# A change to a kernel

A Trainium2 kernel in Tile for eight cores. Each change is traced through the code before it is run; then its result is given, and at the end why.

## The inputs

From the reference program:

~~~python
kernel_name = 'mk_adj_preln_d2_adj_128_7e5ce6'
_drawn_inputs = setup_float32
def setup_float32(seed: int = 0):
    np.random.seed(seed)
    _w = jnp.asarray
    def _rec_inputs():
        import jax
        import jax.numpy as jnp
        _gk = jax.random.key(0)
        x = -0.000929 + 1 * jax.random.normal(jax.random.fold_in(_gk, 1), (3327, 128), jnp.float32)
        _w = (1.0 + jnp.arange(3327, dtype=jnp.float32)) ** -0.5
        _w = _w / _w.mean()
        _pij = jnp.clip(0.00120228 * _w[:, None] * _w[None, :], 0.0, 1.0)
        _a = jax.random.uniform(jax.random.fold_in(_gk, 2), (3327, 3327)) < _pij
        _a = jnp.logical_or(_a, jnp.eye(3327, dtype=bool))
        _af = _a.astype(jnp.float32)
        _af = _af * jax.random.uniform(jax.random.fold_in(_gk, 3), (3327, 3327), jnp.float32, 0.05, 1)
        adj = _af
        return x, adj
    x, adj = _rec_inputs()
    def _L0_gnn_setup():
        import jax, jax.numpy as jnp
        import numpy as np
        N = 8192
        F = 128
        key = jax.random.key(0)
        k1, k2, k3 = jax.random.split(key, 3)
        x = jax.random.normal(k1, (N, F), dtype=jnp.float32)
        adj = jax.random.uniform(k2, (N, N), dtype=jnp.float32)
        limit = float(np.sqrt(6.0 / (F + F)))
        weight = jax.random.uniform(k3, (F, F), dtype=jnp.float32, minval=-limit, maxval=limit)
        return {'x': x, 'adj': adj, 'weight': weight}
    _L0_gnn_all = _L0_gnn_setup()
    _L0_gnn_in = {k: v for k, v in _L0_gnn_all.items() if k in ('weight', )}
    del _L0_gnn_all
    def _L1_gnn_setup():
        import jax, jax.numpy as jnp
        import numpy as np
        N = 1024
        D = 128
        H = 8
        key = jax.random.key(0)
        ks = jax.random.split(key, 7)
        s = (D * H) ** (-0.5)
        return {'x': jax.random.normal(ks[0], (N, D), dtype=jnp.float32), 'spatial_encoding': jax.random.normal(ks[1], (N, N), dtype=jnp.float32), 'edge_encoding': jax.random.normal(ks[2], (N, N), dtype=jnp.float32), 'Wq': jax.random.normal(ks[3], (D * H, D), dtype=jnp.float32) * s, 'Wk': jax.random.normal(ks[4], (D * H, D), dtype=jnp.float32) * s, 'Wv': jax.random.normal(ks[5], (D * H, D), dtype=jnp.float32) * s, 'Wo': jax.random.normal(ks[6], (D, D * H), dtype=jnp.float32) * s}
    _L1_gnn_all = _L1_gnn_setup()
    _L1_gnn_in = {k: v for k, v in _L1_gnn_all.items() if k in ('Wq', 'Wk', 'Wv', 'Wo', )}
    del _L1_gnn_all
    return {
        "x": x,
        "adj": adj,
        "L0_gnn_weight": _L0_gnn_in["weight"],
        "L1_gnn_Wq": _L1_gnn_in["Wq"],
        "L1_gnn_Wk": _L1_gnn_in["Wk"],
        "L1_gnn_Wv": _L1_gnn_in["Wv"],
        "L1_gnn_Wo": _L1_gnn_in["Wo"],
    }
def setup_float32(seed=0):
    import zlib
    import numpy as np
    out = dict(_drawn_inputs(seed))
    spreads = {}
    factors = {'L1_gnn_Wq': 8.0, 'L1_gnn_Wk': 8.0, 'L1_gnn_Wv': 6.345, 'L1_gnn_Wo': 8.0}
    for name, (base, spread) in spreads.items():
        noise = np.random.default_rng([zlib.crc32(name.encode()), seed]).standard_normal(out[name].shape)
        drawn = base * np.exp(spread * noise) if base else spread * noise
        out[name] = jnp.asarray(drawn.astype(out[name].dtype))
    for name, factor in factors.items():
        out[name] = (out[name] * factor).astype(out[name].dtype)
    return out
def setup_inputs():
    return {k: jnp.asarray(v).astype(jnp.bfloat16) for k, v in setup_float32(0).items()}
~~~

## The kernel

This version passes the check below.

~~~python
from contextlib import ExitStack
import concourse.bass as bass
from concourse import mybir
from concourse.masks import make_identity
AF = mybir.ActivationFunctionType
ALU = mybir.AluOpType
AX = mybir.AxisListType
BF = mybir.dt.bfloat16
F32 = mybir.dt.float32
I32 = mybir.dt.int32
ET = mybir.EngineType
PSUM = bass.MemoryType.PSUM
N = 3327
NP = 3328
T = 26
HD = 16
SC = 128.0 ** -0.5
GROUPS = [list(range(8))]
LX = 3568
PIECES = [1, 1, 1, 1, 2, 2, 3, 3, 4, 4, 4]
S_MAX = 30.0
L_LO, L_HI = 1e-6, 1e8
def input_shard_spec():
    return {}
def rows(t):
    return 128 if t < T - 1 else 127
def kernel(tc, ins, outs):
    nc = tc.nc
    x, adj, w0 = ins["x"], ins["adj"], ins["L0_gnn_weight"]
    wq, wk, wv, wo = (ins["L1_gnn_W" + c] for c in "qkvo")
    out = outs[0]
    pid = nc.partition_id()
    row_m = pid * 416
    row_l = nc.s_assert_within(pid * 416 + 415 - (pid + 1) // 8, 0, N - 1)
    row_x = nc.s_assert_within(pid * 416 - (pid + 7) // 8, 0, N - 1)
    starts = [sum(PIECES[:k]) for k in range(len(PIECES))]
    e_dram = [nc.dram_tensor("e_dram%d" % k, [n, 128, NP], BF) for k, n in enumerate(PIECES)]
    def e_of(t):
        k = max(k for k in range(len(PIECES)) if starts[k] <= t)
        return e_dram[k][t - starts[k]]
    ctx = ExitStack()
    with ctx:
        const = ctx.enter_context(tc.tile_pool(name="const", bufs=1))
        ident = const.tile([128, 128], BF, name="ident")
        make_identity(nc, ident[:])
        identf = const.tile([128, 128], F32, name="identf")
        make_identity(nc, identf[:])
        epsc = const.tile([128, 1], F32, name="epsc")
        nc.vector.memset(epsc[:], -0.5)
        hmask = const.tile([128, HD], F32, name="hmask")
        nmask = const.tile([128, 1], F32, name="nmask")
        iz = const.tile([128, 384], BF, name="iz")
        izv = const.tile([128, 272], BF, name="izv")
        izo = const.tile([128, 272], BF, name="izo")
        qT = const.tile([128, LX], BF, name="qT")
        kT = const.tile([128, LX], BF, name="kT")
        gq = const.tile([128, 27, HD, 8], BF, name="gq")
        gk = const.tile([128, 27, HD, 8], BF, name="gk")
        gv = const.tile([128, 8, 417], BF, name="gv")
        wvT = const.tile([128, 8, 128], BF, name="wvT")
        xT = const.tile([128, 417], BF, name="xT")
        vsb = const.tile([128, HD, T, 9], BF, name="vsb")
        wot = const.tile([128, 8, 128], BF, name="wot")
        ohat = const.tile([128, 8, 417], BF, name="ohat")
        oT = const.tile([128, 417], BF, name="oT")
        xx = const.tile([105, 4, 128], F32, name="xx")
        esb = const.tile([128, T, 416], BF, name="esb")
        ex = const.tile([104, 8, 128], BF, name="ex")
        okc = const.tile([128, 3], F32, name="okc")
        flag = const.tile([1, 1], I32, name="flag")
        ep = ctx.enter_context(tc.tile_pool(name="ep", bufs=4))
        e_tiles = {}
        def load_e(pr, t):
            e = ep.tile([128, NP], BF, name="e")
            nc.sync.dma_start(e[0:rows(t), :], e_of(t)[0:rows(t), :])
            e_tiles[pr, t] = e
        with tc.tile_pool(name="p0", bufs=1) as p0, tc.tile_pool(name="p0w", bufs=2) as p0w, \
                tc.tile_pool(name="ps0", bufs=6, space=PSUM) as ps0, \
                tc.tile_pool(name="ps1", bufs=1, space=PSUM) as ps1, \
                tc.manual_schedule(engines={ET.PE, ET.Activation, ET.DVE, ET.Pool, ET.SP}):
            adjw = p0.tile([105, 4, NP], BF, name="adjw")
            for k in range(4):
                nc.vector.memset(adjw[:, k, N:NP], 0.0)
            xw = p0.tile([105, 4, 128], BF, name="xw")
            nc.scalar.dma_start(xw[0:103], x[bass.ds(row_m, 412), :].rearrange("(p k) f -> p k f", k=4))
            for k in range(4):
                nc.sync.dma_start(adjw[0:103, k, 0:N], adj[bass.ds(row_m, 412), :].rearrange("(p k) m -> p k m", k=4)[:, k, :])
            nc.scalar.dma_start(adjw[103:104, 0:3, 0:N], adj[bass.ds(row_m + 412, 3), :].rearrange("(p k) m -> p k m", p=1))
            nc.scalar.dma_start(adjw[103:104, 3:4, 0:N], adj[bass.ds(row_l, 1), :].rearrange("(p k) m -> p k m", p=1))
            nc.gpsimd.dma_start(adjw[104:105, :, 0:N], adj[bass.ds(row_x, 1), :].unsqueeze(1).to_broadcast([1, 4, N]))
            nc.gpsimd.dma_start(xw[103:104, 0:3, :], x[bass.ds(row_m + 412, 3), :].rearrange("(p k) f -> p k f", p=1))
            nc.gpsimd.dma_start(xw[103:104, 3:4, :], x[bass.ds(row_l, 1), :].rearrange("(p k) f -> p k f", p=1))
            nc.gpsimd.dma_start(xw[104:105], x[bass.ds(row_x, 1), :].unsqueeze(1).to_broadcast([1, 4, 128]))
            wn = {}
            for nm, w in (("q", wq), ("k", wk), ("v", wv)):
                wn[nm] = p0.tile([128, 8, 128], BF, name="wn" + nm)
                nc.sync.dma_start(wn[nm][:], w[:, :].rearrange("(b p) f -> p b f", p=128))
            w0s = p0.tile([128, 128], BF, name="w0s")
            nc.sync.dma_start(w0s[:], w0[:, :])
            won = p0.tile([128, 128, 8], BF, name="won")
            nc.sync.dma_start(won[:], wo[:, :].rearrange("c (j h) -> c j h", h=8))
            nc.gpsimd.memset(iz[:], 0.0)
            nc.gpsimd.tensor_copy(iz[:, 128:256], ident[:])
            nc.gpsimd.tensor_copy(izv[:], iz[:, bass.ds(112 - 16 * pid, 272)])
            nc.gpsimd.tensor_copy(izo[:], iz[:, bass.ds(16 * pid, 272)])
            nc.gpsimd.memset(ex[96:104, :, :], 0.0)
            nc.gpsimd.memset(vsb[:, :, :, 8:9], 1.0)
            spin = p0.tile([128, 512], BF, name="spin")
            nc.vector.memset(spin[:], 1.0)
            pw = ps1.tile([128, 512], F32, name="pw", tag="w")
            def warm(n):
                for k in range(n):
                    nc.tensor.matmul(pw[:], lhsT=spin[:, 0:128], rhs=spin[:], start=True, stop=True)
            warm(14)
            nc.vector.tensor_reduce(hmask[:], identf[:].rearrange("p (i h) -> p i h", h=8), AX.X, ALU.add)
            nc.vector.tensor_scalar(nmask[:], identf[:, 127:128], -1.0, 1.0, ALU.mult, ALU.add)
            def pool_rsqrt(dst, src):
                nc.gpsimd.tensor_tensor(dst, src, epsc[0:105, :].to_broadcast([105, 4]), ALU.pow)
            def ln_stats(src):
                st = p0w.tile([105, 4, 6], F32, name="st")
                mv = p0w.tile([105, 4, 2], F32, name="mv")
                rs = p0w.tile([105, 4], F32, name="rs")
                for k in range(4):
                    nc.vector.bn_stats(st[:, k, :], src[:, k, :])
                for k in range(4):
                    nc.vector.bn_aggr(mv[:, k, :], st[:, k, :])
                nc.vector.tensor_scalar_add(mv[:, :, 1], mv[:, :, 1], 1e-5)
                pool_rsqrt(rs[:], mv[:, :, 1])
                return mv, rs
            def ln_apply(dst, src, mv, rs):
                for k in range(4):
                    nc.vector.tensor_scalar(dst[:, k, :], src[:, k, :], mv[:, k, 0:1], rs[:, k:k + 1], ALU.subtract, ALU.mult)
            CD = 1472
            dgp = p0.tile([105, 2, 4], F32, name="dgp")
            junk = p0.tile([105, NP - CD], BF, name="junk")
            adjT = p0.tile([104, 32, 420], BF, name="adjT")
            pas = {}
            def degree(k):
                nc.vector.tensor_reduce(dgp[:, 0, k:k + 1], adjw[:, k, 0:CD], AX.X, ALU.add)
                nc.scalar.activation(junk[:], adjw[:, k, CD:NP], AF.Copy, accum_out=dgp[:, 1, k:k + 1])
            def turn(k, v):
                pa = ps0.tile([104, 8, 106], BF, name="pa", tag="tr")
                for u in range(8):
                    R, j = 2 * v + u // 4, u % 4
                    nc.tensor.transpose(pa[:, u, 0:105], adjw[:, k, 416 * R + j:416 * R + 416:4], ident[0:105, 0:105])
                pas[k, v] = pa
            def keep(k, v, act=False):
                cp = nc.scalar.copy if act else nc.vector.tensor_copy
                cp(adjT[:, 8 * v:8 * v + 8, 105 * k:105 * k + 105], pas[k, v][:, :, 0:105])
            def expand(t2):
                pe = ps0.tile([128, 2, 4, 104], BF, name="pe", tag="tr")
                for t in (t2, t2 + 1):
                    for k in range(4):
                        nc.tensor.transpose(pe[:, t - t2, k, :], adjw[0:104, k, 128 * t:128 * t + 128], ident[0:104, 0:104])
                nc.scalar.activation(esb[:, t2:t2 + 2, :].rearrange("m t (p k) -> m t k p", k=4), pe[:], AF.Exp, scale=2.0)
            def send(k0, k1):
                with tc.collective(replica_groups=GROUPS, shared_outs=[e_dram[k][:, :, :] for k in range(k0, k1)], sems=k1 - k0) as cc:
                    incs = []
                    for kk in range(k0, k1 + 1):
                        if kk < k1:
                            incs.append(sum(cc.remote_dma_broadcast_einops(
                                e_dram[kk][t].rearrange("p (r n) -> p r n", r=8), esb[:, starts[kk] + t, :],
                                remote_sem=cc.sems[kk - k0], repeat="R p n -> S p R n") for t in range(PIECES[kk])))
                        if kk > k0:
                            cc.wait_inc(cc.sems[kk - 1 - k0], incs[kk - 1 - k0], acquire=[e_dram[kk - 1][:, :, :]])
            def degree_scale():
                nc.vector.tensor_add(dinw[:], dgp[:, 0, :], dgp[:, 1, :])
                nc.vector.tensor_scalar_add(dinw[:], dinw[:], 1.0 + 1e-8)
                pool_rsqrt(dinw[:], dinw[:])
            hw = p0.tile([105, 4, 128], BF, name="hw")
            hsw = p0.tile([105, 4, 128], BF, name="hsw")
            dinw = p0.tile([105, 4], F32, name="dinw")
            for k in range(4):
                degree(k)
                if k == 1:
                    mv, rs = ln_stats(xw)
                if k == 3:
                    degree_scale()
                for v in range(4):
                    turn(k, v)
                if k == 2:
                    ln_apply(hw, xw, mv, rs)
                for v in range(4):
                    if (k, v) == (3, 2):
                        for i in range(4):
                            nc.vector.tensor_scalar(hsw[:, i, :], hw[:, i, :], 0.0, dinw[:, i:i + 1], ALU.max, ALU.mult)
                    keep(k, v, v == 1 or (v == 3 and k >= 1))
            hsa = p0.tile([104, 8, 512], BF, name="hsa")
            with tc.collective(replica_groups=GROUPS, shared_outs=[hsa[:]], sems=1) as cc:
                (recv,) = cc.sems
                inc = cc.remote_dma_broadcast_einops(hsa[:], hsw[0:104].rearrange("p k f -> p (k f)"), remote_sem=recv, repeat="R p f -> S p R f")
                cc.wait_inc(recv, inc, acquire=[hsa[:]])
            for t2 in range(0, 2, 2):
                expand(t2)
            send(0, 2)
            wT = {}
            for nm in "qkv":
                pz = ps0.tile([128, 8, 128], BF, name="pz", tag="tr")
                for b in range(8):
                    nc.tensor.transpose(pz[:, b, :], wn[nm][:, b, :], ident[:])
                wT[nm] = wvT if nm == "v" else p0.tile([128, 8, 128], BF, name="wT" + nm)
                nc.vector.tensor_copy(wT[nm][:], pz[:].rearrange("f b q -> f (b q)").rearrange("f (j h) -> f h j", h=8))
            pz = ps0.tile([128, 8, 128], BF, name="pz", tag="tr")
            for h in range(8):
                nc.tensor.transpose(pz[:, h, :], won[:, :, h], ident[:])
            nc.vector.tensor_copy(wot[:], pz[:])
            for t2 in range(2, 10, 2):
                expand(t2)
            pag = ps1.tile([128, 420], F32, name="pag", tag="a")
            for k in range(4):
                nc.tensor.matmul(pag[:, 105 * k:105 * k + 105], lhsT=hsw[:, k, :], rhs=ident[0:105, 0:105],
                                 start=(k == 0), stop=False, skip_group_check=True)
            for u in range(32):
                nc.tensor.matmul(pag[:], lhsT=hsa[:, u // 4, 128 * (u % 4):128 * (u % 4) + 128], rhs=adjT[:, u, :], start=False, stop=(u == 31), skip_group_check=True)
            agT = p0.tile([128, 420], BF, name="agT")
            nc.vector.tensor_copy(agT[:], pag[:])
            po = ps1.tile([105, 4, 128], F32, name="po", tag="a")
            for k in range(4):
                nc.tensor.matmul(po[:, k, :], lhsT=agT[:, 105 * k:105 * k + 105], rhs=w0s[:], start=True, stop=True)
            for k in range(4):
                nc.scalar.activation(xx[:, k, :], po[:, k, :], AF.Relu, scale=dinw[:, k:k + 1])
            for k in range(4):
                nc.vector.tensor_add(xx[:, k, :], xx[:, k, :], xw[:, k, :])
            h2 = p0.tile([105, 4, 128], BF, name="h2")
            mv, rs = ln_stats(xx)
            ln_apply(h2, xx, mv, rs)
            for t2 in range(10, T, 2):
                expand(t2)
            for t in range(2):
                load_e(0, t)
            send(2, len(PIECES))
            warm(3)
            ph = ps1.tile([128, 4, 106], BF, name="ph", tag="a")
            for k in range(4):
                nc.tensor.transpose(ph[:, k, 0:105], h2[:, k, :], ident[0:105, 0:105])
            nc.vector.tensor_scalar_max(xT[:, 1:417].rearrange("f (p k) -> f k p", k=4), ph[:, :, 0:104], 0.0)
            nc.vector.tensor_scalar_max(xT[:, 0:1], ph[:, 0, 104:105], 0.0)
            def project(nm, g, acts):
                pl = ps1.tile([128, 8, HD], F32, name="pl", tag="a")
                for h in range(8):
                    pg = ps0.tile([128, 417], F32, name="pg", tag="tr")
                    nc.tensor.matmul(pg[:], lhsT=wT[nm][:, h, :], rhs=xT[:], start=True, stop=True)
                    cp = nc.scalar.copy if h in acts else nc.vector.tensor_copy
                    cp(g[:, 0:26, :, h].rearrange("j t i -> j i t"), pg[:, 0:416].rearrange("j (i t) -> j i t", i=HD))
                for h in range(8):
                    nc.tensor.matmul(pl[:, h, :], lhsT=wT[nm][:, h, :], rhs=xT[:, 26:417:26], start=True, stop=True)
                nc.vector.tensor_copy(g[:, 26, :, :].rearrange("j i h -> j h i"), pl[:])
            def lay(g, dst, cp):
                for t0 in range(0, 27, 8):
                    n = min(8, 27 - t0)
                    pt = ps0.tile([128, 8, 128], BF, name="pt", tag="tr")
                    for t in range(n):
                        nc.tensor.transpose(pt[:, t, :], g[:, t0 + t, :, :].rearrange("j i h -> j (i h)"), ident[:])
                    cp(dst[:, bass.ds(16 * pid + 128 * t0, 128 * n)], pt[:, 0:n, :].rearrange("p t n -> p (t n)"))
            warm(4)
            project("k", gk, (1, 3, 5, 7))
            project("q", gq, (1, 3, 5))
            lay(gk, kT, nc.scalar.copy)
            lay(gq, qT, nc.vector.tensor_copy)
        NU = 13
        with tc.tile_pool(name="kp", bufs=4) as kp, \
                tc.tile_pool(name="pp", bufs=11) as pp, tc.tile_pool(name="rp", bufs=2) as rp, \
                tc.tile_pool(name="bp", bufs=1) as bp, \
                tc.tile_pool(name="pss", bufs=2, space=PSUM) as pss, \
                tc.tile_pool(name="psa", bufs=1, space=PSUM) as psa, \
                tc.manual_schedule(engines={ET.PE, ET.Activation, ET.DVE, ET.Pool}):
            units = [(h, c) for c in range(6) for h in range(2)] + [None]
            total = T * NU
            LAG = 3
            NG = (total + 2) // 3
            state = {}
            big = bp.tile([128, 2, 3, 9 * HD], F32, name="big")
            okp = bp.tile([128, 2, 3], F32, name="okp")
            bad = bp.tile([128, 2, 2, T], F32, name="bad")
            def emit_qk(pr, g):
                kz = state["kz", pr]
                us = [(u // NU, u % NU) for u in range(3 * g, min(3 * g + 3, total))]
                s = pss.tile([128, 3, 512], F32, name="s")
                for j, (t, u) in enumerate(us):
                    for h in range(2):
                        i = 2 * pr + h
                        lo = 128 - i
                        lhsT = kz[h][:, lo + 128 * t:lo + 128 * t + 128]
                        if units[u] is None:
                            nc.tensor.matmul(s[:, j, 256 * h:256 * h + 256], lhsT=lhsT, rhs=qT[:, lo + 3072:lo + 3328],
                                             start=(h == 0), stop=True, skip_group_check=True)
                        elif units[u][0] == h:
                            c = units[u][1]
                            nc.tensor.matmul(s[:, j, :], lhsT=lhsT, rhs=qT[:, lo + 512 * c:lo + 512 * c + 512], start=True, stop=True)
                p = pp.tile([128, 3, 512], BF, name="p")
                nc.scalar.activation(p[:, 0:len(us), :], s[:, 0:len(us), :], AF.Exp, scale=SC)
                return us, p
            def emit_mul(pr, us, p):
                j = 0
                while j < len(us):
                    t, u = us[j]
                    m = rows(t)
                    if (pr, t) not in e_tiles:
                        load_e(pr, t)
                    e = e_tiles[pr, t]
                    if units[u] is None:
                        pv = p[0:m, j, :].rearrange("p (h n) -> p h n", h=2)
                        nc.vector.tensor_mul(pv, pv, e[0:m, 3072:3328].unsqueeze(1).to_broadcast([m, 2, 256]))
                        j += 1
                    else:
                        h, c = units[u]
                        n = 2 if h == 0 and j + 1 < len(us) else 1
                        if n == 2:
                            nc.vector.tensor_mul(p[0:m, j:j + 2, :], p[0:m, j:j + 2, :],
                                                 e[0:m, 512 * c:512 * c + 512].unsqueeze(1).to_broadcast([m, 2, 512]))
                        else:
                            nc.vector.tensor_mul(p[0:m, j, :], p[0:m, j, :], e[0:m, 512 * c:512 * c + 512])
                        j += n
            def emit_av(pr, us, p):
                if ("acc", pr) not in state:
                    state["acc", pr] = psa.tile([128, 2, T, 9], F32, name="acc", tag="acc")
                acc = state["acc", pr]
                for j, (t, u) in enumerate(us):
                    m = rows(t)
                    if units[u] is None:
                        subs = [(h, 24 + b, 256 * h + 128 * b) for h in range(2) for b in range(2)]
                    else:
                        subs = [(units[u][0], 4 * units[u][1] + b, 128 * b) for b in range(4)]
                    for h, tn, off in subs:
                        nc.tensor.matmul(acc[:, h, tn, :], lhsT=p[0:m, j, off:off + 128], rhs=vsb[0:m, 2 * pr + h, t, :],
                                         start=(t == 0 and u == 0 and off == 0), stop=(t == T - 1), skip_group_check=True)
            def value(h):
                pg = psa.tile([128, 417], F32, name="pgv", tag="misc" if h % 2 else "acc")
                nc.tensor.matmul(pg[:], lhsT=wvT[:, h, :], rhs=xT[:], start=True, stop=True)
                nc.vector.tensor_copy(gv[:, h, :], pg[:])
            def rotate_v(i):
                pv = psa.tile([128, 8, T], F32, name="pv", tag="misc")
                nc.tensor.matmul(pv[:], lhsT=izv[:, 144 - i:272 - i], rhs=gv[:, :, 26 * i:26 * i + 26], start=True, stop=False)
                nc.tensor.matmul(pv[:], lhsT=izv[:, 16 - i:144 - i], rhs=gv[:, :, 26 * i + 1:26 * i + 27], start=False, stop=True)
                nc.vector.tensor_copy(vsb[:, i, :, 0:8].rearrange("p t h -> p h t"), pv[:])
            def mask_k(pr, a, b):
                for h in range(2):
                    lo = 128 - 2 * pr - h
                    nc.vector.tensor_scalar_mul(state["kz", pr][h][:, lo + a:lo + b], kT[:, lo + a:lo + b],
                                                hmask[:, 2 * pr + h:2 * pr + h + 1])
            def make_k(pr):
                state["kz", pr] = [kp.tile([128, LX], BF, name="kz") for h in range(2)]
            def take(pr):
                acc = state["acc", pr]
                if pr < HD // 2 - 1:
                    a = rp.tile([128, 2, T, 9], F32, name="a")
                    nc.vector.tensor_copy(a[:], acc[:])
                    state["acc", pr] = a
            def finish(pr):
                acc = state["acc", pr]
                rl = rp.tile([128, 2, T], F32, name="rl")
                nc.vector.reciprocal(rl[:], acc[:, :, :, 8])
                nc.vector.tensor_mul(rl[:, :, T - 1], rl[:, :, T - 1], nmask[:].to_broadcast([128, 2]))
                ob = rp.tile([128, 2, 8, T], BF, name="ob")
                for h in range(2):
                    nc.vector.tensor_mul(ob[:, h].rearrange("p h t -> p t h"), acc[:, h, :, 0:8],
                                         rl[:, h, :].unsqueeze(2).to_broadcast([128, T, 8]))
                state["ob", pr] = ob
            def norms(c):
                g = gq if c == 0 else gk
                for u in range(3):
                    s8 = bp.tile([128, 9 * HD, 8], BF, name="s8")
                    gu = g[:, 9 * u:9 * u + 9].rearrange("j t i h -> j (t i) h")
                    nc.gpsimd.tensor_mul(s8[:], gu, gu)
                    s4 = bp.tile([128, 9 * HD, 4], F32, name="s4")
                    nc.gpsimd.tensor_add(s4[:], s8[:, :, 0:4], s8[:, :, 4:8])
                    nc.gpsimd.tensor_add(s4[:, :, 0:2], s4[:, :, 0:2], s4[:, :, 2:4])
                    nc.gpsimd.tensor_add(big[:, c, u, :], s4[:, :, 0], s4[:, :, 1])
            def sums():
                l = state["acc", 0][:, :, :, 8]
                nc.gpsimd.tensor_scalar(bad[:, 0], l, L_LO, None, ALU.is_ge)
                nc.gpsimd.tensor_scalar(bad[:, 1], l, L_HI, None, ALU.is_le)
                nc.gpsimd.tensor_mul(bad[:, 0], bad[:, 0], bad[:, 1])
                nc.gpsimd.tensor_scalar(bad[:, 0], bad[:, 0], -1.0, 1.0, ALU.mult, ALU.add)
            def reduce(c, u):
                nc.vector.tensor_reduce(okp[:, c, u:u + 1], big[:, c, u, :], AX.X, ALU.max)
            def collect():
                nc.vector.tensor_reduce(okc[:, 0:1], bad[:, 0], AX.XY, ALU.max)
                nc.vector.tensor_reduce(okc[:, 1:3], okp[:], AX.X, ALU.max)
            def decide():
                pk = psa.tile([1, 3, 128], F32, name="pk", tag="misc")
                for c in range(3):
                    nc.tensor.matmul(pk[:, c, :], lhsT=okc[:, c:c + 1], rhs=identf[:], start=True, stop=True)
                v = bp.tile([1, 4], F32, name="v")
                nc.vector.tensor_reduce(v[:, 0:3], pk[:], AX.X, ALU.max)
                nc.gpsimd.tensor_mul(v[:, 3:4], v[:, 1:2], v[:, 2:3])
                nc.gpsimd.tensor_scalar(v[:, 3:4], v[:, 3:4], (S_MAX / SC) ** 2, None, ALU.is_le)
                nc.gpsimd.tensor_scalar(v[:, 0:1], v[:, 0:1], -1.0, 1.0, ALU.mult, ALU.add)
                nc.gpsimd.tensor_mul(v[:, 3:4], v[:, 3:4], v[:, 0:1])
                nc.gpsimd.tensor_scalar(v[:, 3:4], v[:, 3:4], -1.0, 1.0, ALU.mult, ALU.add)
                nc.gpsimd.tensor_copy(flag[:], v[:, 3:4])
            def unrotate(pr):
                ob = state["ob", pr]
                pr_t = psa.tile([128, 8, 53], F32, name="prot", tag="misc")
                for h in range(2):
                    i = 2 * pr + h
                    nc.tensor.matmul(pr_t[:, :, 26 * h:26 * h + 26], lhsT=izo[:, i:i + 128], rhs=ob[:, h],
                                     start=(h == 0), stop=False, skip_group_check=True)
                    nc.tensor.matmul(pr_t[:, :, 26 * h + 1:26 * h + 27], lhsT=izo[:, 128 + i:256 + i], rhs=ob[:, h],
                                     start=False, stop=True, skip_group_check=True)
                w = 52 * pr
                if pr == 0:
                    nc.vector.tensor_copy(ohat[:, :, 0:53], pr_t[:])
                else:
                    nc.vector.tensor_copy(ohat[:, :, w + 1:w + 53], pr_t[:, :, 1:53])
                    nc.vector.tensor_add(ohat[:, :, w], ohat[:, :, w], pr_t[:, :, 0])
            def out_proj(pr):
                a, b = 52 * pr, 52 * pr + (52 if pr < HD // 2 - 1 else 53)
                pj = psa.tile([128, 53], F32, name="pj", tag="misc")
                for h in range(8):
                    nc.tensor.matmul(pj[:, 0:b - a], lhsT=wot[:, h, :], rhs=ohat[:, h, a:b], start=(h == 0), stop=(h == 7))
                nc.vector.tensor_copy(oT[:, a:b], pj[:, 0:b - a])
            pend = []
            for pr in range(HD // 2):
                if pr == 0:
                    make_k(0)
                    mask_k(0, 0, 512)
                for g in range(NG):
                    us, p = emit_qk(pr, g)
                    pend.append((pr, g, us, p))
                    if pr == 0 and g < 8:
                        value(g)
                    if pr == 0 and g in (8, 9):
                        rotate_v(g - 8)
                    lag = LAG if pr else max(LAG, min(9, 14 - g // 2))
                    while len(pend) > lag or (pend[0][0] < pr and g >= 1):
                        a = pend.pop(0)
                        emit_av(a[0], a[2], a[3])
                        if a[1] == NG - 1:
                            take(a[0])
                    emit_mul(pr, us, p)
                    if pr > 0 and g == 3:
                        finish(pr - 1)
                    if pr == 0 and g in (10, 12, 14):
                        mask_k(0, 512 * g - 4608, min(NP, 512 * g - 3584))
                    if pr == 0 and g >= 20 and g % 4 == 0 and 2 + (g - 20) // 4 < HD:
                        rotate_v(2 + (g - 20) // 4)
                    if pr < HD // 2 - 1 and g == 79:
                        make_k(pr + 1)
                    if pr < HD // 2 - 1 and g >= 80 and g % 4 == 0 and g < 80 + 4 * 4:
                        mask_k(pr + 1, 208 * (g - 80), 208 * (g - 80) + 832)
                    if pr == 1 and g in (40, 60):
                        norms(g // 60)
                    if pr == 1 and g == 24:
                        sums()
                    if pr == 2 and g in (25, 30, 35, 40, 45, 50):
                        reduce((g - 25) // 15, (g - 25) // 5 % 3)
                    if pr == 2 and g == 55:
                        collect()
                    if pr == 2 and g == 60:
                        decide()
                    if pr == HD // 2 - 1 and g == 40:
                        exact = nc.values_load(flag[0:1, 0:1], min_val=0, max_val=1)
                    if pr > 0 and g == 12:
                        unrotate(pr - 1)
                    if pr > 0 and g == 18:
                        out_proj(pr - 1)
            for a in pend:
                emit_av(a[0], a[2], a[3])
            finish(HD // 2 - 1)
            unrotate(HD // 2 - 1)
            out_proj(HD // 2 - 1)
        with tc.If(exact != 0):
            with tc.tile_pool(name="xk", bufs=1) as xk, tc.tile_pool(name="xps", bufs=2, space=PSUM) as xps, \
                    tc.tile_pool(name="xpt", bufs=2, space=PSUM) as xpt, tc.tile_pool(name="xpa", bufs=1, space=PSUM) as xpa:
                kz = xk.tile([128, NP], BF, name="kz")
                oi = xk.tile([128, 8, T], BF, name="oi")
                ad = xk.tile([128, N], BF, name="ad")
                sc = xk.tile([128, N], F32, name="sc")
                mx = xk.tile([128, 1], F32, name="mx")
                p = xk.tile([128, N], BF, name="p")
                rl = xk.tile([128, 1], F32, name="rl")
                nc.vector.memset(ohat[:], 0.0)
                with tc.For_i(0, HD, 1) as i:
                    nc.vector.tensor_scalar_mul(kz[:], kT[:, bass.ds(128 - i, NP)], hmask[:, bass.ds(i, 1)])
                    with tc.For_i(0, T, 1) as tt:
                        nc.sync.dma_start(ad[0:127, :], adj[bass.ds(128 * tt, 127), :])
                        nc.sync.dma_start(ad[127:128, :], adj[bass.ds(nc.s_assert_within(128 * tt + 127 - tt // (T - 1), 0, N - 1), 1), :])
                        for c in range(7):
                            a, b = 512 * c, min(N, 512 * c + 512)
                            ps = xps.tile([128, 512], F32, name="ps")
                            nc.tensor.matmul(ps[:, 0:b - a], lhsT=qT[:, bass.ds(128 - i + 128 * tt, 128)], rhs=kz[:, a:b], start=True, stop=True)
                            nc.vector.scalar_tensor_tensor(sc[:, a:b], ps[:, 0:b - a], SC / 2, ad[:, a:b], ALU.mult, ALU.add)
                        nc.vector.tensor_reduce(mx[:], sc[:], AX.X, ALU.max)
                        nc.vector.tensor_scalar_mul(mx[:], mx[:], -2.0)
                        nc.scalar.activation(p[:], sc[:], AF.Exp, bias=mx[:], scale=2.0)
                        acc = xpa.tile([128, 9], F32, name="acc")
                        for t0 in range(0, T, 8):
                            ts = range(t0, min(T, t0 + 8))
                            pt = xpt.tile([128, 8, 128], BF, name="pt")
                            ptb = xk.tile([128, 8, 128], BF, name="ptb", tag="ptb")
                            for t in ts:
                                nc.tensor.transpose(pt[0:rows(t), t - t0, :], p[:, 128 * t:128 * t + rows(t)], ident[:])
                            for u in (range(t0, min(T - 1, t0 + 8)), range(T - 1, T)):
                                if u[0] in ts:
                                    m = rows(u[0])
                                    nc.vector.tensor_copy(ptb[0:m, u[0] - t0:u[-1] + 1 - t0, :], pt[0:m, u[0] - t0:u[-1] + 1 - t0, :])
                            for t in ts:
                                nc.tensor.matmul(acc[:], lhsT=ptb[0:rows(t), t - t0, :],
                                                 rhs=vsb[0:rows(t), bass.ds(i, 1), t, :].rearrange("p i c -> p (i c)"),
                                                 start=(t == 0), stop=(t == T - 1))
                        nc.vector.reciprocal(rl[:], acc[:, 8:9])
                        nc.vector.tensor_scalar_mul(oi[:, :, bass.ds(tt, 1)].rearrange("p h t -> p (h t)"), acc[:, 0:8], rl[:])
                    nc.vector.tensor_scalar_mul(oi[:, :, T - 1], oi[:, :, T - 1], nmask[:])
                    pr_t = xpa.tile([128, 8, 27], F32, name="xrot")
                    nc.tensor.matmul(pr_t[:, :, 0:26], lhsT=izo[:, bass.ds(i, 128)], rhs=oi[:], start=True, stop=False, skip_group_check=True)
                    nc.tensor.matmul(pr_t[:, :, 1:27], lhsT=izo[:, bass.ds(128 + i, 128)], rhs=oi[:], start=False, stop=True, skip_group_check=True)
                    nc.vector.tensor_add(ohat[:, :, bass.ds(26 * i, 27)], ohat[:, :, bass.ds(26 * i, 27)], pr_t[:])
                pj = xpa.tile([128, 417], F32, name="xpj")
                for h in range(8):
                    nc.tensor.matmul(pj[:], lhsT=wot[:, h, :], rhs=ohat[:, h, :], start=(h == 0), stop=(h == 7))
                nc.vector.tensor_copy(oT[:], pj[:])
        with tc.tile_pool(name="p2", bufs=1) as p2, tc.tile_pool(name="ps2", bufs=1, space=PSUM) as ps2:
            pf = ps2.tile([104, 4, 128], BF, name="pf")
            pe = ps2.tile([1, 128], BF, name="pe")
            for k in range(4):
                nc.tensor.transpose(pf[:, k, :], oT[:, 1 + k:417:4], ident[:])
            nc.tensor.transpose(pe[:], oT[:, 0:1], ident[:])
            fin = p2.tile([104, 512], BF, name="fin")
            nc.vector.tensor_add(fin[:], pf[:].rearrange("p k c -> p (k c)"), xx[0:104].rearrange("p k c -> p (k c)"))
            exl = p2.tile([1, 128], BF, name="exl")
            nc.vector.tensor_copy(exl[:], pe[:])
            every = p2.tile([104, 8, 512], BF, name="every")
            with tc.collective(replica_groups=GROUPS, shared_outs=[every[:], ex[103:104, :, :]], sems=1) as cc:
                (recv,) = cc.sems
                inc = cc.remote_dma_broadcast_einops(every[:], fin[:], remote_sem=recv, repeat="R p f -> S p R f")
                inc += cc.remote_dma_broadcast_einops(ex[103:104, :, :], exl[:], remote_sem=recv, repeat="R p f -> S p R f")
                cc.wait_inc(recv, inc, acquire=[every[:], ex[103:104, :, :]])
            nc.vector.tensor_add(every[96:104, 0:7, 384:512], every[96:104, 0:7, 384:512], ex[96:104, 1:8, :])
            late = out[0:2912, :].rearrange("(r p k) f -> p r (k f)", p=104, k=4)
            nc.sync.dma_start(late[0:96], every[0:96, 0:7, :])
            nc.sync.dma_start(late[96:104], every[96:104, 0:7, :])
            nc.scalar.dma_start(out[2912:3324, :].rearrange("(p k) f -> p (k f)", k=4), every[0:103, 7, :])
            nc.scalar.dma_start(out[3324:N, :].rearrange("(p k) f -> p (k f)", p=1), every[103:104, 7, 0:384])
~~~

## The check

Each version is built for the chip and then run in the instruction-level simulator with its race detector on. The run must end, and the outputs must be finite and agree with the reference within bounds. A version can fail by a data race, a semaphore race, a deadlock, NaN or inf, wrong values, a read of memory that it has not written, or a refusal by the build. The simulator fills memory that was never written with NaN and refuses most reads of bytes that still belong to an earlier tile. Tile gives a tile its slot at its first write; tiles of one tag take their slots in the order in which the code first writes them, while other ready work may be reordered; a deadlock over slots is found when the kernel is built.

## Change 1, to the kernel above

~~~diff
--- before.py
+++ after.py
@@ -259,23 +259,22 @@
             lay(gq, qT, nc.vector.tensor_copy)
         NU = 13
         with tc.tile_pool(name="kp", bufs=4) as kp, \
-                tc.tile_pool(name="pp", bufs=11) as pp, tc.tile_pool(name="rp", bufs=2) as rp, \
+                tc.tile_pool(name="pp", bufs=10) as pp, tc.tile_pool(name="rp", bufs=2) as rp, \
                 tc.tile_pool(name="bp", bufs=1) as bp, \
-                tc.tile_pool(name="pss", bufs=2, space=PSUM) as pss, \
+                tc.tile_pool(name="pss", bufs=1, space=PSUM) as pss, \
                 tc.tile_pool(name="psa", bufs=1, space=PSUM) as psa, \
                 tc.manual_schedule(engines={ET.PE, ET.Activation, ET.DVE, ET.Pool}):
             units = [(h, c) for c in range(6) for h in range(2)] + [None]
             total = T * NU
             LAG = 3
-            NG = (total + 2) // 3
             state = {}
             big = bp.tile([128, 2, 3, 9 * HD], F32, name="big")
             okp = bp.tile([128, 2, 3], F32, name="okp")
             bad = bp.tile([128, 2, 2, T], F32, name="bad")
-            def emit_qk(pr, g):
+            def emit_qk(pr, us, wide):
                 kz = state["kz", pr]
-                us = [(u // NU, u % NU) for u in range(3 * g, min(3 * g + 3, total))]
-                s = pss.tile([128, 3, 512], F32, name="s")
+                s = pss.tile([128, 4 if wide else 3, 512], F32, name="s", tag="s%d" % wide)
+                state["spare"] = s
                 for j, (t, u) in enumerate(us):
                     for h in range(2):
                         i = 2 * pr + h
@@ -287,9 +286,12 @@
                         elif units[u][0] == h:
                             c = units[u][1]
                             nc.tensor.matmul(s[:, j, :], lhsT=lhsT, rhs=qT[:, lo + 512 * c:lo + 512 * c + 512], start=True, stop=True)
-                p = pp.tile([128, 3, 512], BF, name="p")
+                p = pp.tile([128, 4, 512], BF, name="p")
                 nc.scalar.activation(p[:, 0:len(us), :], s[:, 0:len(us), :], AF.Exp, scale=SC)
-                return us, p
+                return p
+            def spare(n, shape):
+                s = state["spare"]
+                return s[0:n, s.shape[1] - 1, 0:shape[0] * shape[1]].rearrange("p (a b) -> p a b", b=shape[1])
             def emit_mul(pr, us, p):
                 j = 0
                 while j < len(us):
@@ -325,14 +327,14 @@
                         nc.tensor.matmul(acc[:, h, tn, :], lhsT=p[0:m, j, off:off + 128], rhs=vsb[0:m, 2 * pr + h, t, :],
                                          start=(t == 0 and u == 0 and off == 0), stop=(t == T - 1), skip_group_check=True)
             def value(h):
-                pg = psa.tile([128, 417], F32, name="pgv", tag="misc" if h % 2 else "acc")
+                pg = psa.tile([128, 417], F32, name="pgv", tag="acc")
                 nc.tensor.matmul(pg[:], lhsT=wvT[:, h, :], rhs=xT[:], start=True, stop=True)
                 nc.vector.tensor_copy(gv[:, h, :], pg[:])
             def rotate_v(i):
-                pv = psa.tile([128, 8, T], F32, name="pv", tag="misc")
-                nc.tensor.matmul(pv[:], lhsT=izv[:, 144 - i:272 - i], rhs=gv[:, :, 26 * i:26 * i + 26], start=True, stop=False)
-                nc.tensor.matmul(pv[:], lhsT=izv[:, 16 - i:144 - i], rhs=gv[:, :, 26 * i + 1:26 * i + 27], start=False, stop=True)
-                nc.vector.tensor_copy(vsb[:, i, :, 0:8].rearrange("p t h -> p h t"), pv[:])
+                pv = psa.tile([128, 8, T], F32, name="pv", tag="acc")[:] if i < 2 else spare(128, (8, T))
+                nc.tensor.matmul(pv, lhsT=izv[:, 144 - i:272 - i], rhs=gv[:, :, 26 * i:26 * i + 26], start=True, stop=False)
+                nc.tensor.matmul(pv, lhsT=izv[:, 16 - i:144 - i], rhs=gv[:, :, 26 * i + 1:26 * i + 27], start=False, stop=True)
+                nc.vector.tensor_copy(vsb[:, i, :, 0:8].rearrange("p t h -> p h t"), pv)
             def mask_k(pr, a, b):
                 for h in range(2):
                     lo = 128 - 2 * pr - h
@@ -378,11 +380,11 @@
                 nc.vector.tensor_reduce(okc[:, 0:1], bad[:, 0], AX.XY, ALU.max)
                 nc.vector.tensor_reduce(okc[:, 1:3], okp[:], AX.X, ALU.max)
             def decide():
-                pk = psa.tile([1, 3, 128], F32, name="pk", tag="misc")
+                pk = spare(1, (3, 128))
                 for c in range(3):
                     nc.tensor.matmul(pk[:, c, :], lhsT=okc[:, c:c + 1], rhs=identf[:], start=True, stop=True)
                 v = bp.tile([1, 4], F32, name="v")
-                nc.vector.tensor_reduce(v[:, 0:3], pk[:], AX.X, ALU.max)
+                nc.vector.tensor_reduce(v[:, 0:3], pk, AX.X, ALU.max)
                 nc.gpsimd.tensor_mul(v[:, 3:4], v[:, 1:2], v[:, 2:3])
                 nc.gpsimd.tensor_scalar(v[:, 3:4], v[:, 3:4], (S_MAX / SC) ** 2, None, ALU.is_le)
                 nc.gpsimd.tensor_scalar(v[:, 0:1], v[:, 0:1], -1.0, 1.0, ALU.mult, ALU.add)
@@ -391,7 +393,7 @@
                 nc.gpsimd.tensor_copy(flag[:], v[:, 3:4])
             def unrotate(pr):
                 ob = state["ob", pr]
-                pr_t = psa.tile([128, 8, 53], F32, name="prot", tag="misc")
+                pr_t = spare(128, (8, 53))
                 for h in range(2):
                     i = 2 * pr + h
                     nc.tensor.matmul(pr_t[:, :, 26 * h:26 * h + 26], lhsT=izo[:, i:i + 128], rhs=ob[:, h],
@@ -400,65 +402,72 @@
                                      start=False, stop=True, skip_group_check=True)
                 w = 52 * pr
                 if pr == 0:
-                    nc.vector.tensor_copy(ohat[:, :, 0:53], pr_t[:])
+                    nc.vector.tensor_copy(ohat[:, :, 0:53], pr_t)
                 else:
                     nc.vector.tensor_copy(ohat[:, :, w + 1:w + 53], pr_t[:, :, 1:53])
                     nc.vector.tensor_add(ohat[:, :, w], ohat[:, :, w], pr_t[:, :, 0])
             def out_proj(pr):
                 a, b = 52 * pr, 52 * pr + (52 if pr < HD // 2 - 1 else 53)
-                pj = psa.tile([128, 53], F32, name="pj", tag="misc")
+                pj = spare(128, (1, 53))[:, 0, :]
                 for h in range(8):
                     nc.tensor.matmul(pj[:, 0:b - a], lhsT=wot[:, h, :], rhs=ohat[:, h, a:b], start=(h == 0), stop=(h == 7))
                 nc.vector.tensor_copy(oT[:, a:b], pj[:, 0:b - a])
+            jobs = {pr: [(12, lambda pr=pr: unrotate(pr - 1)), (18, lambda pr=pr: out_proj(pr - 1))] for pr in range(1, HD // 2)}
+            jobs[0] = [(20 + 4 * k, lambda k=k: rotate_v(2 + k)) for k in range(HD - 2)]
+            jobs[2].append((56, decide))
             pend = []
+            wide = 1
             for pr in range(HD // 2):
                 if pr == 0:
                     make_k(0)
                     mask_k(0, 0, 512)
-                for g in range(NG):
-                    us, p = emit_qk(pr, g)
-                    pend.append((pr, g, us, p))
+                done = g = 0
+                while done < total:
+                    job = jobs[pr].pop(0)[1] if wide and jobs[pr] and jobs[pr][0][0] <= g else None
+                    n = min(4 if wide and not job else 3, total - done)
+                    us = [(u // NU, u % NU) for u in range(done, done + n)]
+                    done += n
+                    p = emit_qk(pr, us, wide)
+                    wide = 1 - wide
+                    pend.append((pr, done == total, us, p))
                     if pr == 0 and g < 8:
                         value(g)
-                    if pr == 0 and g in (8, 9):
-                        rotate_v(g - 8)
-                    lag = LAG if pr else max(LAG, min(9, 14 - g // 2))
+                    if pr == 0 and g in (7, 8):
+                        rotate_v(g - 7)
+                    lag = LAG if pr else max(LAG, min(8, 14 - g // 2))
                     while len(pend) > lag or (pend[0][0] < pr and g >= 1):
                         a = pend.pop(0)
                         emit_av(a[0], a[2], a[3])
-                        if a[1] == NG - 1:
+                        if a[1]:
                             take(a[0])
                     emit_mul(pr, us, p)
                     if pr > 0 and g == 3:
                         finish(pr - 1)
                     if pr == 0 and g in (10, 12, 14):
                         mask_k(0, 512 * g - 4608, min(NP, 512 * g - 3584))
-                    if pr == 0 and g >= 20 and g % 4 == 0 and 2 + (g - 20) // 4 < HD:
-                        rotate_v(2 + (g - 20) // 4)
-                    if pr < HD // 2 - 1 and g == 79:
+                    if pr < HD // 2 - 1 and g == 67:
                         make_k(pr + 1)
-                    if pr < HD // 2 - 1 and g >= 80 and g % 4 == 0 and g < 80 + 4 * 4:
-                        mask_k(pr + 1, 208 * (g - 80), 208 * (g - 80) + 832)
+                    if pr < HD // 2 - 1 and g in (68, 72, 76, 80):
+                        mask_k(pr + 1, 208 * (g - 68), 208 * (g - 68) + 832)
                     if pr == 1 and g in (40, 60):
                         norms(g // 60)
                     if pr == 1 and g == 24:
                         sums()
                     if pr == 2 and g in (25, 30, 35, 40, 45, 50):
                         reduce((g - 25) // 15, (g - 25) // 5 % 3)
-                    if pr == 2 and g == 55:
+                    if pr == 2 and g == 54:
                         collect()
-                    if pr == 2 and g == 60:
-                        decide()
                     if pr == HD // 2 - 1 and g == 40:
                         exact = nc.values_load(flag[0:1, 0:1], min_val=0, max_val=1)
-                    if pr > 0 and g == 12:
-                        unrotate(pr - 1)
-                    if pr > 0 and g == 18:
-                        out_proj(pr - 1)
+                    if job:
+                        job()
+                    g += 1
             for a in pend:
                 emit_av(a[0], a[2], a[3])
             finish(HD // 2 - 1)
+            state["spare"] = pss.tile([128, 4, 512], F32, name="s", tag="s1")
             unrotate(HD // 2 - 1)
+            state["spare"] = pss.tile([128, 3, 512], F32, name="s", tag="s0")
             out_proj(HD // 2 - 1)
         with tc.If(exact != 0):
             with tc.tile_pool(name="xk", bufs=1) as xk, tc.tile_pool(name="xps", bufs=2, space=PSUM) as xps, \
~~~

### Trace

1. The diff in order.
 - Pools: `pp` 11 to 10 bufs; `pss` 2 to 1; `NG` removed.
 - `emit_qk(pr, us, wide)`: score tile of 4 or 3 banks under tags `s1`/`s0`; `p` becomes `[128, 4, 512]`; `state["spare"] = s`.
 - `spare`: a view of the last bank of the current score tile.
 - `value`, `rotate_v(0)` and `rotate_v(1)` go to tag `acc`; other `rotate_v`, `decide`, `unrotate` and `out_proj` go to `spare`; tag `misc` is gone.
 - Loop: `jobs` lists, a `wide` toggle, a boolean last-group mark, lag cap 9 to 8, and moved `g` values for `rotate_v`, `make_k`, `mask_k`, `collect` and `decide`.
 - Tail: new `s1` and `s0` tiles for the last `unrotate` and `out_proj`.

2. PSUM space. `s1` is 4 × 2 KiB = 4 banks and `s0` is 3. `acc` is 2·26·9·4 = 1872 B, one bank; `pgv` (1668 B) and `pv` (832 B) fit in it. 4 + 3 + 1 = 8 banks. The Trainium skill's PSUM page gives 8 banks per partition, so it fits exactly.

3. SBUF space. `pp` goes from 11·3072 = 33792 B to 10·4096 = 40960 B, which is 7168 B more. Added up: const about 83.3 kB (esb 21632, vsb 7488, qT and kT 14272, gq and gk 13824, gv and ohat about 13376, the rest small), `ep` 26624, `kp` 28544, `pp` 40960, `rp` about 5.9 kB, `bp` about 8.5 kB. The total is near 193.9 kB against about 212,800 B usable. About 19 kB remain.

4. Does every unit run once? `total` = 338. At pr 0, g=0 is wide: units 0–3; g=1: 4–6; g=2: 7–10. A middle wide group with a job takes 3. `n = min(..., total - done)` trims the last group, and `done == total` marks only it, so `take` runs once for each pr from 0 to 6 (the last groups of pr 7 are drained after the loop, without `take`). `wide` carries across pr, so a later pr may begin narrow, which changes nothing but the parity. pr 0 has about (338+14)/3.5 ≈ 100 groups; the others about 97. All `g` tests up to 80 are reached.

5. Can a job's bank collide with scores? A job is popped only if `wide`; then `n` is at most 3, so scores use banks 0–2 of `s1`, and `Exp` reads `s[:, 0:len(us), :]`. `spare` picks `s.shape[1] - 1` = 3. `job()` runs at the end of the same iteration, before the next `emit_qk` replaces `state["spare"]`. PE writes and DVE reads touch bank 3 while Activation reads banks 0–2: different banks. The next `s1` tile, two groups later, waits for the release of this one, which depends on all accessors, the job's DVE read among them. No overlap is left.

6. Accumulation bits in bank 3. It held old scores, with bits set. `rotate_v` starts with `start=True`. `unrotate` has `start=(h == 0)` on the first matmul: it clears the whole bank, then columns 1–25 add and 26 overwrites; h=1 adds at 26, overwrites 27–51, and its second matmul fills 52. All 53 columns of 8 are written before being read; 424 floats fit in 512. `decide` uses three non-accumulating starts. `out_proj` starts at h=0. The first-matmul clear on the PSUM page covers only that bank, so scores keep theirs.

7. The `acc` tag at the start. `value(0..7)` run at g=0..7, each tile serialised through one slot by the DVE copy. At g=7 `value(7)` precedes `rotate_v(0)`, so `gv` is complete. At g=8 `rotate_v(1)` precedes the pop loop. Could attention output start earlier? Lag at g=7 is max(3, min(8, 11)) = 8 with 8 pending; at g=8 there are 9 pending and lag is 8, so the first `emit_av` comes just after `rotate_v(1)`. vsb heads 0 and 1 exist by then, and the accumulator is written last in tag order. The timing is exact but closed.

8. `p` slots. p0–p9 fill ten slots. p10 at g=10 needs p0, whose `emit_av` was issued at g=8, before `emit_qk` of g=10. Each `emit_av` needs an `emit_mul` issued in an earlier iteration. Later the lag shrinks to 3, so pressure falls.

9. Is there a queue cycle with single score slots? PE's scores for g+2 wait for `Exp` of g and any DVE job read of g. That DVE read waits on PE job matmuls already issued, and on `emit_mul` of g, which needs `Exp` of g and the `e` load. `Exp` of g needs PE scores g and an older `emit_av`. Every dependency points back in the order of issue, so no cycle forms.

10. Masked keys. For pr 0, t=4 first appears at unit 52; groups 0–13 cover 49 units, so g=14 holds units 49–52. Columns 512–1535 were masked at g=10. t=12 (unit 156, near g=44) needs columns from 1536, masked at g=12. For later pr: `make_k` at 67, then g=68, 72, 76, 80 give 0–832, 832–1664, 1664–2496, 2496–3328. That covers the range before the next pr; `kp` still has 4 bufs for two pairs.

11. Job dates. `rotate_v(2+k)` falls at even g = 20+4k up to 72 in pr 0, wide each time; vsb heads 2 and 3 are first needed in pr 1. `unrotate` at g=12 or 13 follows `finish` at g=3; `out_proj` at 18 or 19 follows it. In pr 2, reduces end at 50, `collect` at 54, `decide` at 56 or 57; `flag` is loaded in pr 7. The lambdas bind `pr=pr` and `k=k`.

12. Remaining details. `emit_mul` pairs h=0 with the next unit, always h=1 of the same c and t, within four as within three. `Exp` over four banks is 2048 elements, under the ScalarE page's 4K PSUM limit. In the tail, the new `s1` tile's bank 3 takes the last `unrotate` and the new `s0` tile's bank 2 the last `out_proj`; both wait for earlier users through their tags. `[:, 0, :]` on the (1, 53) view gives the `[128, 53]` that is written before its copy.

13. Weighing. No fault was followed to a failure. The riskiest new access is a job matmul in bank 3 of a live score tile; it is closed by `n = min(4 if wide and not job else 3, total - done)` with `job()` run before the next `emit_qk`. The next is the shared `acc` slot, closed by the lag of 8 at g=8. The forecast is a pass, with residual doubt about builder details such as `s.shape` on a tile.

Verdict before the run: it passes the check (chance of passing: 88 in 100).

### Result

The version passed the check.

## Why change 1 passed

A near version deadlocked:

~~~text
concourse.bass_interp.DeadlockException: Deadlock detected!
Tile pv_1058 (needed by I-1059, InstMatmult from kernel.py::335) is waiting for a slot of tag 'acc' of pool 'psa' (bufs=1); all of that tag's slots are held by acc_1033.
Tile e_1461 (needed by I-1462, InstDMACopy from kernel.py::75) is waiting for a slot of tag 'e' (without tag= or offset=, a tile's tag is its name) of pool 'ep' (bufs=4); all of that tag's slots are held by e_1019, e_1123, e_1213, e_1337.
If the tiles on a line above must be live at the same time, raise bufs= for their tag or give some of them another tag.
[cut]
~~~

From that version to this one:

~~~diff
--- before.py
+++ after.py
@@ -433,6 +433,6 @@
                     if pr == 0 and g < 8:
                         value(g)
-                    if pr == 0 and g in (8, 9):
-                        rotate_v(g - 8)
+                    if pr == 0 and g in (7, 8):
+                        rotate_v(g - 7)
                     lag = LAG if pr else max(LAG, min(8, 14 - g // 2))
                     while len(pend) > lag or (pend[0][0] < pr and g >= 1):
~~~

The fragile place is tag `acc` of `psa` (`bufs=1`), which now carries the `value` tiles, the first two `rotate_v` tiles and the accumulator of `emit_av`. The pair-0 accumulator holds the slot until `take(0)`, after the last group, so every other early user must come before the first `emit_av`.

The lag is 8 at g=7 and g=8. At g=7 eight groups are pending and nothing pops; at g=8 nine are pending and one pops. `if pr == 0 and g in (7, 8): rotate_v(g - 7)` places head 1 at g=8, ahead of the pop loop, so `acc` is first written last.

The near version called `rotate_v(1)` at g=9, after the g=8 pop. Its message fits: `pv_1058` waits for tag `acc`, held by `acc_1033`. The accumulator's release needs later products, which PE issues behind the stuck matmul, and the DVE copy of `take`, which follows them. The waiting `e_1461` is likely a consequence. That order would also read head 1 of `vsb` before its write; not run.

The deciding rule comes from the code, the message and the text of the check: one slot, filled in order of first writes. In the starting kernel `rotate_v` used tag `misc`, and lag 9 put the first pop at g=9, after `rotate_v(1)`.

On a chip. No chip run of this version is shown, and a pass in the simulator leaves that open.

The trace in hindsight. The forecast was right. Step 7 decided it: eight pending at g=7, nine at g=8, lag 8, and `rotate_v(1)` ahead of the first pop.

One step is false. Step 10 says "unit 156, near g=44": groups 0–43 cover 148 units, g=44 takes 148–150, g=45 takes 151–153, so unit 156 falls in g=46. The mask at g=12 still precedes it.

The pass settles the doubt about `s.shape` on a tile, and it settles for the build that the eight banks and the SBUF total fit. No step rested on left-out lines.

To carry over. When, under `manual_schedule`, temporaries are moved onto the one-slot tag of a long-lived accumulator, recount from the lag formula the iteration of the accumulator's first write, and check that every temporary is issued before it, including within that iteration, or else after the accumulator's last access.
